# A change to a kernel

A Trainium2 kernel in raw Bass for eight cores. Each change is traced through the code before it is run; then its result is given, and at the end why.

## The inputs

From the reference program:

~~~python
kernel_name = 'mk_vit_tower_cls_d1_tok_img512_d41d87'
~~~

The reference program's inputs, by name, type and shape, before any split over the cores:

~~~text
x: float32 [16, 32, 32, 29]
cls_tok: float32 [1, 1, 512]
L0_tok_W: float32 [29, 512]
L0_attn_log_lambda: float32 [128]
L0_attn_B: float32 [128, 512]
L0_attn_C: float32 [512, 128]
L0_attn_log_dt: float32 []
L0_ffn_Wa: float32 [3, 160, 160]
L0_ffn_ba: float32 [3, 160]
L0_ffn_Ws: float32 [3, 160, 160]
L0_ffn_bs: float32 [3, 160]
~~~

## The kernel

This version passes the check below. Parts that the changes do not touch are left out, as marked.

~~~python
import math
from contextlib import ExitStack
import numpy as np
import concourse.bass as bass
from concourse import mybir
F32 = mybir.dt.float32
F32R = mybir.dt.float32r
BF16 = mybir.dt.bfloat16
I32 = mybir.dt.int32
ALU = mybir.AluOpType
ACT = mybir.ActivationFunctionType
AX = mybir.AxisListType
P = 128
CORES = 8
GROUP = 512
SLOTS = 128
SLOT_BASE = 2048.0
PASS = ((1, 2), (3,), (4,))
BLK = 32
NB = P // BLK
EPS = 1e-5
HALF = 0.5
ROW_CAP = 3e38
OPC_ADD, ALU_LO, OP_START, NIB_A = 25, 16, 10, 0
IN_OP = OP_START + OPC_ADD
X_OP = 80 + OPC_ADD
FIELDS, NIB = 4, 16
RESULT = 100
OUT_LO, RES_END = 128, 192
DELTA = 2 * NIB + 1
NFEAT = 9
PIPE_ROWS = 2 * NFEAT
KF = 64
GE = P + BLK
RW = GE + 2
MAGIC = 1.5 * 2.0 ** 23
C_IDENT, C_NTRI, C_SLOT, C_NIBW, C_HOT, C_VAR, C_ROW, C_ONE, C_END = np.cumsum(
    [0, P, P, SLOTS, FIELDS * NIB, NIB, 8, 1, 1]).tolist()
F_MAIN, F_MAIN_REM, F_REM_MAIN, F_REM, F_W3, F_B3, F_END = np.cumsum([0, 2 * P, 2 * BLK, 2 * P, P, 3 * BLK, 1]).tolist()
def position_table(seq_len, d_model):
    position = np.arange(seq_len, dtype=np.float32)[:, None]
    div_term = np.exp(np.arange(0, d_model, 2, dtype=np.float32) * (-math.log(10000.0) / d_model))
    pe = np.zeros((seq_len, d_model), dtype=np.float32)
    pe[:, 0::2] = np.sin(position * div_term)
    pe[:, 1::2] = np.cos(position * div_term)
    return pe
def constants(pe, batch):
# ... lines 48 to 52 left out
    k[:, C_NIBW:C_HOT] = np.tile(NIB - np.arange(NIB), FIELDS)
# ... lines 54 to 59 left out
def after(eng, sem, count):
    if count > 0:
        eng.wait_ge(sem, count)
def vit_layer(nc, x_rep, x_nat, bw, lam, consts, peT_in, pe, wc, cls, ffn, wf, out):
    BATCH, D = out.shape[0], out.shape[2]
    TOK = out.shape[1] - 1
    NS = P
    F = x_nat.shape[1]
    GT = GROUP
    TPG = GT // P
    TILES = TOK // P
    G = BATCH * TOK // GT
    HALVES = TILES // TPG
    DC = D // P
    RG = NS + BLK
    WARM, WARM_MORE, WARM_ON = 10, 4, (3, 4, 3, 3)
    assert D == 512 and F <= BLK - 1 and TILES == 2 * TPG
    def tiles(g):
        return TPG + 1 if g == 1 else TPG
    def tile0(g):
        return TPG * ((g - 1) // BATCH)
    def h_index(g, c):
        return c if g == 1 else 1 + TPG * (g - 1) + c
    def pass_of(g):
        return [g in groups for groups in PASS].index(True) + 1
    def whole(p):
        return slice(h_index(PASS[p - 1][0], 0), h_index(PASS[p - 1][-1], tiles(PASS[p - 1][-1]) - 1) + 1)
    def width(p):
        return whole(p).stop - whole(p).start
    def place(g, c):
        return h_index(g, c) - whole(pass_of(g)).start
    MAIN = len(PASS)
    MOST = width(1)
# ... lines 93 to 96 left out
    PASSES = MAIN + len(more)
    STORES = 3 * G + 1
    which = list(range(1, MAIN + 1)) + [p for n, p, j in more]
    def turns(n):
        return sum(len(PASS[p - 1]) for p in which[:n])
    ctx = ExitStack()
    with ctx:
        def sb(name, shape, dt=F32):
            return ctx.enter_context(nc.sbuf_tensor(name, shape, dt))
        def sem(name):
            return ctx.enter_context(nc.semaphore(name))
        BW = sb("BW", [P, DC, RG])
# ... lines 109 to 148 left out
        w_feat = sb("w_feat", [P, 8, P], F32R)
        xr = sb("xr", [P, G, GT])
        xT = sb("xT", [P, G, GT], F32R)
        x_in = sb("x_in", [P, G, TPG, F])
        q_prod = sb("q_prod", [P, TPG, F])
        eps_col = sb("eps_col", [P, 1])
        q_sum, ve1, sd1 = sb("q_sum", [P, TPG]), sb("ve1", [P, TPG]), sb("sd1", [P, TPG])
        rs1 = sb("rs1", [P, 4, TPG])
        state_in = sb("state_in", [P, 2, TPG, NS])
        stateT = sb("stateT", [P, 2, GT])
        ALL = 1 + TPG * G
        h1 = sb("h1", [P, ALL, D])
        o_sb = sb("o_sb", [P, ALL, D])
        h_sum, h_neg, h_sq = (sb(n, [P, ALL]) for n in ("h_sum", "h_neg", "h_sq"))
        ve2, sd2, thr = (sb(n, [P, TPG + 1]) for n in ("ve2", "sd2", "thr"))
        rs2 = sb("rs2", [P, 5, TPG + 1])
        out_scale, out_bias = sb("out_scale", [P, ALL]), sb("out_bias", [P, ALL])
        first_hit = sb("first_hit", [P, TPG + 1, FIELDS * NIB])
        hit_max, hit_pos = sb("hit_max", [P, TPG + 1, FIELDS]), sb("hit_pos", [P, TPG + 1, FIELDS])
        op_c, op_y = sb("op_c", [P, TPG + 1, 2]), sb("op_y", [P, TPG + 1, 2])
        either, pre = sb("either", [P, TPG + 1, 2]), sb("pre", [P, TPG + 1, 2])
        masks = sb("masks", [P, ALL, 2], F32R)
        feat = sb("feat", [P, TPG + 1, NFEAT], F32R)
        feat_rows = sb("feat_rows", [P, ALL, KF], F32R)
        active = sb("active", [P, ALL], BF16)
        active_sum = sb("active_sum", [P, ALL], BF16)
        slot_of = sb("slot_of", [P, ALL])
        over = sb("over", [P, MAIN])
        over_any = sb("over_any", [P, 1])
        over_flag = sb("over_flag", [P, 1], I32)
        slot_more = sb("slot_more", [P, MOST])
        sel = sb("sel", [P, 2, MOST, SLOTS], F32R)
        selT = sb("selT", [SLOTS, MOST, P], BF16)
        featT = sb("featT", [P, SLOTS], F32R)
        hid1 = sb("hid1", [P, 5, SLOTS])
        w3_of = sb("w3_of", [SLOTS, 3, RW])
        terms = sb("terms", [SLOTS, 3, GE + 1])
        res, res_up, res_int = sb("res", [SLOTS, 3]), sb("res_up", [SLOTS, 2]), sb("res_int", [SLOTS, 2])
        delta = sb("delta", [SLOTS, DELTA + 1], BF16)
        u_ps = ctx.enter_context(nc.psum_tensor("u_ps", [P, 6 * 512], F32))
        first = [u_ps[:, 512 * n:512 * (n + 1)] for n in range(6)]
        last = [ctx.enter_context(nc.psum_tensor(f"bank{n}", [P, 512], F32)) for n in range(6, 8)]
        bank = first[0:3] + [first[5], last[0]] + first[3:5] + last[1:2]
        ps_scan = bank[2]
        ps_h = bank[3:5]
        ps_cls = bank[5][0:SLOTS, 0:P]
        ps_sel = bank[7]
        ld_bw, ld_lam, ld_k, ld_wc, ld_ct, ld_cls, ld_ffn, ld_wf = (
            sem(n) for n in ("ld_bw", "ld_lam", "ld_k", "ld_wc", "ld_ct", "ld_cls", "ld_ffn", "ld_wf"))
        ld_peT = [sem(f"ld_peT{n}") for n in range(TILES // 2)]
        ld_pe = [sem(f"ld_pe{n}") for n in range(TILES // 2)]
        ld_xr = [sem(f"ld_xr{n}") for n in range(3)]
        ld_xn = [sem(f"ld_xn{n}") for n in range(3)]
        ones_ready, w_mean_ready, w_mean_sum, w_centred, r_ready, r_part, r_split = (
            sem(n) for n in ("ones_ready", "w_mean_ready", "w_mean_sum", "w_centred", "r_ready", "r_part", "r_split"))
        lam_exp, ld_step, clip_done, decay_exp, weight_ready, t_ready, room_left = (
            sem(n) for n in ("lam_exp", "ld_step", "clip_done", "decay_exp", "weight_ready", "t_ready", "room_left"))
        cls_step, cls_root, clsT_ready, cls_state, cls_ready = (
            sem(n) for n in ("cls_step", "cls_root", "clsT_ready", "cls_state", "cls_ready"))
        pe_proj, pe_copied, r_negated = sem("pe_proj"), sem("pe_copied"), sem("r_negated")
        w_hi, w_split, wf_hi, wf_split, rows_zeroed, bf_ready = (
            sem(n) for n in ("w_hi", "w_split", "wf_hi", "wf_split", "rows_zeroed", "bf_ready"))
        first_hi, first_split, x_hi, x_split, u_ready, w_doubled = (
            sem(n) for n in ("first_hi", "first_split", "x_hi", "x_split", "u_ready", "w_doubled"))
        var_made = sem("var_made")
        var_summed, var_shifted, ve1_ready, sd1_ready = (sem(n) for n in ("var_summed", "var_shifted", "ve1_ready", "sd1_ready"))
        root1 = [sem(f"root1_{n}") for n in range(4)]
        state_scaled, state_turned, stateT_ready = (sem(n) for n in ("state_scaled", "state_turned", "stateT_ready"))
        h_ready, h_added, h_centre, h_squared, ve2_ready, sd2_ready, scale_done, o_scaled = (
            sem(n) for n in ("h_ready", "h_added", "h_centre", "h_squared", "ve2_ready", "sd2_ready", "scale_done", "o_scaled"))
        root2 = [sem(f"root2_{n}") for n in range(5)]
        thr_ready, either_done, pre_done, row_capped, add_marked, masks_done, active_done, sum_done = (
            sem(n) for n in ("thr_ready", "either_done", "pre_done", "row_capped", "add_marked", "masks_done", "active_done", "sum_done"))
        hits_done, max_done, nib_done, op_step, op_done, op_hi, op_split, feat_done, rows_ready = (
            sem(n) for n in ("hits_done", "max_done", "nib_done", "op_step", "op_done", "op_hi", "op_split", "feat_done", "rows_ready"))
        slots_ready, slot_done, over_step, over_ready = (
            sem(n) for n in ("slots_ready", "slot_done", "over_step", "over_ready"))
        sel_ready, gather_ready, selT_ready, gather_copied, selT_copied = (
            sem(n) for n in ("sel_ready", "gather_ready", "selT_ready", "gather_copied", "selT_copied"))
        l1_ready, relu1, w3_ready, w3_copied, l2_ready = (
            sem(n) for n in ("l1_ready", "relu1", "w3_ready", "w3_copied", "l2_ready"))
        ffn_zeroed, b2_main, b2_ready = (sem(n) for n in ("ffn_zeroed", "b2_main", "b2_ready"))
        res_done, res_rounded, res_back, delta_ready, spread_ready, o_done = (
            sem(n) for n in ("res_done", "res_rounded", "res_back", "delta_ready", "spread_ready", "o_done"))
        o_stored, o_restored = sem("o_stored"), sem("o_restored")
        last_scaled, pads_zeroed = sem("last_scaled"), sem("pads_zeroed")
        block = ctx.enter_context(nc.Block())
        def ps_c(n):
            return bank[2 if n == MAIN else 6]
        def ps_hid(n):
            return bank[0 if n == MAIN else 5][:, 0:4 * SLOTS].rearrange("p (k n) -> p k n", k=4)
        def ps_h2(n):
            return bank[0 if n == MAIN else 5][0:SLOTS, 0:2 * RW].rearrange("p (q r) -> p q r", q=2)
        def ps_rest(n):
            return ps_c(n)[:, 2 * P:2 * P + SLOTS]
        def ps_w3(n):
            return bank[1 if n == MAIN else 0][0:SLOTS, 0:3 * RW]
        def u_first(c):
            return bank[(0, 1, 5, 6)[c]][:, 0:RG]
        def u_tile(c):
            return bank[c // 2][:, (c % 2) * RG:(c % 2 + 1) * RG]
        def ps_pe(k):
            return u_first(k) if k < TPG else bank[5 + k % 2][:, 0:RG]
        def own(g):
            return slice(h_index(g, 0), h_index(g, 0) + tiles(g))
        def rows_of(g):
            first = 1 + P * tile0(g)
            return out[(g - 1) % BATCH, first:first + GT, :].rearrange("(c p) d -> p c d", p=P)
        @block.sync
        def _(sp):
            def load_x(part, groups):
                a, b = groups
                sp.dma_start(xr[:, a:b, :], x_rep[:, a * GT:b * GT].rearrange("p (g n) -> p g n", n=GT)
                             ).then_inc(ld_xr[part], 16)
                sp.dma_start(x_in[:, a:b, :, :],
                             x_nat[a * GT:b * GT, :].rearrange("(g c p) f -> p g c f", p=P, c=TPG)).then_inc(ld_xn[part], 16)
            def load_peT(n):
                sp.dma_start(peT[:, 2 * n:2 * n + 2, :, :], peT_in[:, 2 * n:2 * n + 2, :, :]).then_inc(ld_peT[n], 16)
            def load_pe(n):
                sp.dma_start(pe_sb[:, 2 * n:2 * n + 2, :],
                             pe[2 * P * n:2 * P * (n + 1), :].rearrange("(c p) d -> p c d", p=P)).then_inc(ld_pe[n], 16)
            sp.dma_start(lam_sb[:, :], lam).then_inc(ld_lam, 16)
            sp.dma_start(BW[:, :, :], bw).then_inc(ld_bw, 16)
            load_peT(0)
            sp.dma_start(xr[:, 0, :], x_rep[:, 0:GT]).then_inc(ld_xr[0], 16)
            load_peT(1)
            sp.dma_start(W4, wc[:, 0:D]).then_inc(ld_wc, 16)
            sp.dma_start(cls_sb[:, :], cls).then_inc(ld_cls, 16)
            sp.dma_start(k_sb[:, :], consts).then_inc(ld_k, 16)
            sp.dma_start(x_in[:, 0, :, :], x_nat[0:GT, :].rearrange("(c p) f -> p c f", p=P)).then_inc(ld_xn[0], 16)
            sp.dma_start(CT, wc[:, D:2 * D]).then_inc(ld_ct, 16)
            load_x(1, (1, 2))
            sp.dma_start(wf_sb[:, :, :], wf).then_inc(ld_wf, 16)
            load_pe(0)
            load_peT(2)
            load_pe(1)
            load_peT(3)
            load_pe(2)
            load_pe(3)
            load_x(2, (2, G))
            def halves(a, b):
                return ffn[:, a:b].rearrange("p (m k) -> p m k", m=2)
            sp.dma_start(w2_of[:, :, 0:P], halves(F_MAIN, F_MAIN_REM)).then_inc(ld_ffn, 16)
            sp.dma_start(w2_of[:, :, P:GE], halves(F_MAIN_REM, F_REM_MAIN)).then_inc(ld_ffn, 16)
            sp.wait_ge(ffn_zeroed, 1)
            sp.dma_start(w2_low[:, :, 0:P], halves(F_REM_MAIN, F_REM)).then_inc(ld_ffn, 16)
            for k in range(4):
                r = slice(BLK * k, BLK * (k + 1))
                sp.dma_start(w2_low[r, k // 2, P:GE], ffn[r, F_REM + BLK * k:F_REM + BLK * (k + 1)]).then_inc(ld_ffn, 16)
            for m in range(2):
                row = slice(NFEAT * m + NFEAT - 1, NFEAT * (m + 1))
                for o, q in ((0, 0), (1, 1), (2, 1)):
                    main, low = F_W3 + BLK * q + 2 * o + m, F_W3 + 2 * BLK + 2 * o + m
                    r = slice(BLK * (2 * q + m), BLK * (2 * q + m + 1))
                    sp.dma_start(w3_rows[row, o, 0:P], ffn[:, main:main + 1].rearrange("p o -> o p"), allow_slow_non_contiguous=True
                                 ).then_inc(ld_ffn, 16)
                    sp.dma_start(w3_rows[row, o, P:GE], ffn[r, low:low + 1].rearrange("p o -> o p"), allow_slow_non_contiguous=True
                                 ).then_inc(ld_ffn, 16)
                sp.dma_start(w3_rows[row, :, GE:GE + 1], ffn[m:m + 5:2, F_B3:F_END].unsqueeze(0), allow_slow_non_contiguous=True).then_inc(ld_ffn, 16)
            def store(g, cols):
                sp.dma_start(rows_of(g)[:, :, cols], o_sb[:, h_index(g, 0):h_index(g, TPG), cols]).then_inc(o_stored, 16)
            for g in range(1, G):
                sp.wait_ge(o_scaled, g)
                store(g, slice(0, OUT_LO))
                store(g, slice(RES_END, D))
            sp.wait_ge(o_done, 1)
            sp.dma_start(out[:, 0, :], o_sb[0:BATCH, TPG, :]).then_inc(o_stored, 16)
            store(1, slice(OUT_LO, RES_END))
            store(2, slice(OUT_LO, RES_END))
            sp.wait_ge(o_scaled, G)
            sp.wait_ge(last_scaled, 1)
            store(G, slice(0, OUT_LO))
            store(G, slice(RES_END, D))
            sp.wait_ge(o_done, 2)
            store(3, slice(OUT_LO, RES_END))
            sp.wait_ge(over_ready, 1)
            again = sp.value_load(over_flag[0:1, 0:1], min_val=0, max_val=1)
            with sp.If(again > 0):
                sp.wait_ge(o_done, PASSES)
                for g in range(1, G):
                    sp.dma_start(rows_of(g)[:, :, OUT_LO:RES_END],
                                 o_sb[:, h_index(g, 0):h_index(g, TPG), OUT_LO:RES_END]).then_inc(o_restored, 16)
                sp.dma_start(out[:, 0, :], o_sb[0:BATCH, TPG, :]).then_inc(o_restored, 16)
                sp.wait_ge(o_restored, 16 * G)
            sp.wait_ge(o_done, MAIN)
            store(G, slice(OUT_LO, RES_END))
            sp.wait_ge(o_stored, 16 * STORES)
        @block.gpsimd
        def _(pool):
            g_ = nc.gpsimd
            g_.iota(t_row[:, :], pattern=[[1, TOK]], base=0, channel_multiplier=0,
                    allow_small_or_imprecise_dtypes=True).then_inc(t_ready, 1)
            g_.memset(ones_bf[:, :], 1.0)
            pool.wait_ge(ld_bw, 16)
            g_.tensor_copy(BW2[:, :, 0:NS], BW[:, :, 0:NS])
            g_.tensor_scalar(BW2[:, :, NS:RG], BW[:, :, NS:RG], 2.0, None, ALU.mult).then_inc(w_doubled, 1)
            g_.memset(w2_low[:, :, P:GE], 0.0)
            g_.memset(w3_rows[:, :, :], 0.0).then_inc(ffn_zeroed, 1)
            g_.memset(feat_rows[:, :, :].bitcast(F32), 0.0).then_inc(rows_zeroed, 1)
            pool.wait_ge(rows_zeroed, 1)
            def split_x(g):
                pool.wait_ge(ld_xr[min(g - 1, 2)], 16)
                g_.tensor_scalar(xT[:, g - 1, :], xr[:, g - 1, :], 1.0, None, ALU.mult).then_inc(x_hi, 1)
                pool.wait_ge(x_hi, g - 1)
                g_.tensor_tensor(xT[64:P, g - 1, :], xr[64:P, g - 1, :], xT[64:P, g - 1, :].bitcast(F32), ALU.subtract
                                 ).then_inc(x_split, 1)
                pool.wait_ge(x_split, g - 1)
            pool.wait_ge(state_scaled, 1)
            split_x(2)
            pool.wait_ge(ld_k, 16)
            g_.tensor_copy(ntri_bf[:, :], k_sb[:, C_NTRI:C_SLOT]).then_inc(bf_ready, 1)
            pool.wait_ge(bf_ready, 1)
            pool.wait_ge(wf_hi, 1)
            r = slice(BLK, KF)
            g_.tensor_tensor(w_feat[r, :, :], wf_sb[r, :, :], w_feat[r, :, :].bitcast(F32), ALU.subtract).then_inc(wf_split, 1)
            pool.wait_ge(wf_split, 1)
            r = slice(0, KF)
            g_.tensor_copy(b2_rows[r, 0:P], w_feat[r, 5, :].bitcast(F32))
            g_.memset(b2_rows[r, GE + 1:RW].bitcast(F32), 0.0)
            g_.tensor_copy(b2_rows[r, GE:GE + 1], k_sb[0:KF, C_ONE:C_END])
            g_.tensor_tensor(b2_rows[r, P:GE], w_feat[r, 7, 0:BLK].bitcast(F32), w_feat[r, 7, BLK:2 * BLK].bitcast(F32), ALU.add
                             ).then_inc(b2_ready, 1)
            for g in range(1, G + 1):
                if g + 2 <= G:
                    split_x(g + 2)
                nt, T, mine = tiles(g), slice(0, tiles(g)), own(g)
                pool.wait_ge(h_centre, g)
                g_.tensor_tensor(op_c[:, T, :], h1[:, mine, X_OP:X_OP + 2], h_neg[:, mine].unsqueeze(2).to_broadcast([P, nt, 2]), ALU.add
                                 ).then_inc(op_step, 1)
                pool.wait_ge(op_step, g)
                pool.wait_ge(root2[4], g)
                g_.tensor_tensor(op_y[:, T, :], op_c[:, T, :], rs2[:, 4, T].unsqueeze(2).to_broadcast([P, nt, 2]), ALU.mult
                                 ).then_inc(op_done, 1)
                pool.wait_ge(op_done, g)
                after(pool, rows_ready, g - 1)
                g_.tensor_copy(feat[:, T, 4:8:2], op_y[:, T, :]).then_inc(op_hi, 1)
                pool.wait_ge(op_hi, g)
                g_.tensor_tensor(feat[:, T, 5:8:2], op_y[:, T, :], feat[:, T, 4:8:2].bitcast(F32), ALU.subtract).then_inc(op_split, 1)
                g_.tensor_scalar(out_scale[:, mine], rs2[:, 4, T], 1.0, None, ALU.add)
                g_.tensor_tensor(out_bias[:, mine], h_neg[:, mine], rs2[:, 4, T], ALU.mult).then_inc(scale_done, 1)
                if g < G:
                    pool.wait_ge(slot_done, g)
                    for c in range(nt):
                        ins = g_.tensor_scalar(sel[:, pass_of(g) % 2, place(g, c), :], slot_no, slot_of[:, h_index(g, c):h_index(g, c) + 1], None, ALU.is_equal)
                    ins.then_inc(sel_ready, 1)
        @block.scalar
        def _(act):
            a = nc.scalar
            act.wait_ge(ld_lam, 16)
            a.activation(lam_sb[:, 0:2 + NS], lam_sb[:, 0:2 + NS], ACT.Exp).then_inc(lam_exp, 1)
            for n in range(HALVES):
                mine = slice(TPG * n, TPG * (n + 1))
                act.wait_ge(clip_done, 2 * n + 1)
                a.activation(weight[:, mine, :], weight[:, mine, :], ACT.Exp).then_inc(decay_exp, 1)
                act.wait_ge(clip_done, 2 * n + 2)
                a.activation(ratio[:, GT * n:GT * (n + 1)], ratio[:, GT * n:GT * (n + 1)], ACT.Exp, scale=-1.0).then_inc(decay_exp, 1)
            act.wait_ge(ld_xr[0], 16)
            a.copy(xT[:, 0, :], xr[:, 0, :]).then_inc(first_hi, 1)
            act.wait_ge(ones_ready, 1)
            a.activation(root_of_one[:, :], mean_ones[:, 0:1], ACT.Sqrt)
            def copy_pe(k):
                if k < TPG:
                    act.wait_ge(state_scaled, TPG)
                else:
                    act.wait_ge(pe_proj, k - TPG + 1)
                a.copy(pe_u[:, k, :], ps_pe(k)).then_inc(pe_copied, 1)
            def sqrt1(g):
                act.wait_ge(ve1_ready, g)
                a.activation(sd1[:, :], ve1[:, :], ACT.Sqrt).then_inc(sd1_ready, 1)
            def sqrt2(g):
                act.wait_ge(h_squared, h_index(g, tiles(g) - 1) + 1)
                after(act, thr_ready, g - 1)
                a.activation(sd2[:, 0:tiles(g)], h_sq[:, own(g)], ACT.Sqrt, bias=eps_col[:, 0:1], scale=1.0 / D ** 3).then_inc(sd2_ready, 1)
            def square(g, c):
                i = h_index(g, c)
                act.wait_ge(h_added, i + 1)
                a.activation(o_sb[:, i, :], h1[:, i, :], ACT.Square, bias=h_sum[:, i:i + 1], scale=-float(D), accum_out=h_sq[:, i:i + 1]
                             ).then_inc(h_squared, 1)
            def scale_out(g, which):
                act.wait_ge(scale_done, g)
                for c in which:
                    i = h_index(g, c)
                    ins = a.activation(o_sb[:, i, :], h1[:, i, :], ACT.Identity, bias=out_bias[:, i:i + 1], scale=out_scale[:, i:i + 1])
                if which[-1] == tiles(g) - 1 or g == G:
                    ins.then_inc(o_scaled, 1)
            def copy_gather(n):
                act.wait_ge(gather_ready, n)
                a.copy(featT[0:KF, :], ps_c(n)[0:KF, P:P + SLOTS]).then_inc(gather_copied, 1)
            def hidden1(n):
                act.wait_ge(l1_ready, n)
                a.activation(hid1[:, 0:4, :], ps_hid(n), ACT.Relu).then_inc(relu1, 1)
                a.activation(hid1[:, 4, :], ps_rest(n), ACT.Relu).then_inc(relu1, 1)
            def copy_w3(n):
                act.wait_ge(w3_ready, n)
                after(act, res_done, n - 1)
                a.copy(w3_of[:, :, :], ps_w3(n).rearrange("p (o r) -> p o r", o=3)).then_inc(w3_copied, 1)
            def copy_selT(n, p, part):
                act.wait_ge(selT_ready, turns(n - 1) + part + 1)
                after(act, spread_ready, n - 1)
                first = part * (width(p) - TPG)
                if part == 0 and p == 1:
                    a.copy(selT[:, TPG, :], ps_cls)
                a.copy(selT[:, first:first + TPG, :], ps_sel[0:SLOTS, :].rearrange("p (c t) -> p c t", t=P)).then_inc(selT_copied, 1)
            act.wait_ge(cls_step, 3)
            a.activation(cls_sd[:, :], cls_ve[:, :], ACT.Sqrt).then_inc(cls_root, 1)
            sqrt1(1)
            for k in range(TPG):
                copy_pe(k)
            act.wait_ge(ld_wf, 16)
            a.copy(w_feat[0:KF, :, :], wf_sb[:, :, :]).then_inc(wf_hi, 1)
            for s in range(G + 1):
                g, e = s + 1, s + 2
                if s == 0:
                    square(g, 0)
                    sqrt1(e)
                    square(g, 1)
                    square(g, 2)
                    square(g, 3)
                    copy_pe(TPG)
                    copy_pe(TPG + 1)
                    square(g, TPG)
                    sqrt2(g)
                    copy_pe(TPG + 2)
                    copy_pe(TPG + 3)
                    scale_out(g, range(TPG))
                    sqrt1(e + 1)
                    scale_out(g, range(TPG, tiles(g)))
                elif s == 1:
                    square(g, 0)
                    square(g, 1)
                    copy_selT(1, 1, 0)
                    square(g, 2)
                    square(g, 3)
                    sqrt2(g)
                    scale_out(g, range(TPG - 1))
                    sqrt1(e + 1)
                    scale_out(g, range(TPG - 1, TPG))
                elif s == 2:
                    square(g, 0)
                    square(g, 1)
                    copy_gather(1)
                    copy_selT(1, 1, 1)
                    square(g, 2)
                    hidden1(1)
                    square(g, 3)
                    sqrt2(g)
                    copy_w3(1)
                    scale_out(g, range(tiles(g)))
                elif s == 3:
                    square(g, 0)
                    copy_gather(2)
                    square(g, 1)
                    square(g, 2)
                    square(g, 3)
                    sqrt2(g)
                    copy_w3(2)
                    copy_selT(2, 2, 0)
                    scale_out(g, range(2))
                else:
                    copy_gather(3)
                    hidden1(3)
                    copy_w3(3)
                    copy_selT(3, 3, 0)
            act.wait_ge(over_ready, 1)
            again = act.value_load(over_flag[0:1, 0:1], min_val=0, max_val=1)
            with act.If(again > 0):
                for n, p, j in more:
                    copy_gather(n)
                    copy_selT(n, p, 0)
                    hidden1(n)
                    copy_w3(n)
                    if len(PASS[p - 1]) > 1:
                        copy_selT(n, p, 1)
            act.nop()
        @block.vector
        def _(dve):
            v = nc.vector
            v.memset(mean_ones[:, :], 1.0 / D).then_inc(ones_ready, 1)
            for tile in (w_feat, b2_rows, featT):
                ins = v.memset(tile[KF:P].bitcast(F32), 0.0)
            ins.then_inc(pads_zeroed, 1)
            v.memset(eps_col[:, :], EPS)
            v.memset(ones_row[:, :], 1.0)
            v.memset(feat[:, :, NFEAT - 1:NFEAT].bitcast(F32), 1.0)
            dve.wait_ge(lam_exp, 1)
            v.tensor_scalar(log_decay[:, :], lam_sb[:, 0:2 + NS], lam_sb[:, 1:2], -1.0, ALU.mult, ALU.mult).then_inc(ld_step, 1)
            v.tensor_scalar(rate[:, :], lam_sb[:, 0:1], lam_sb[:, 1:2], 0.0, ALU.mult, ALU.max).then_inc(ld_step, 1)
            dve.wait_ge(ld_step, 2)
            v.tensor_scalar(log_decay[:, :], log_decay[:, :], 0.0, None, ALU.min).then_inc(ld_step, 1)
            def clip(n):
                for c in range(TPG * n, TPG * (n + 1)):
                    ins = v.tensor_scalar(weight[:, c, :], log_decay[:, 2:2 + NS], t_col[:, c:c + 1], -30.0, ALU.mult, ALU.max)
                ins.then_inc(clip_done, 1)
            def clip_turned(n):
                cols = slice(GT * n, GT * (n + 1))
                v.tensor_scalar(ratio[:, cols], t_row[:, cols], log_decay[:, 0:1], 30.0, ALU.mult, ALU.add).then_inc(room_left, 1)
                dve.wait_ge(room_left, n + 1)
                v.tensor_scalar(ratio[:, cols], ratio[:, cols], rate[:, 0:1], 0.0, ALU.min, ALU.max).then_inc(clip_done, 1)
            dve.wait_ge(ld_step, 3)
            clip(0)
            dve.wait_ge(t_ready, 1)
            clip_turned(0)
            dve.wait_ge(w_mean_ready, 1)
            v.reduce_sum(w_mean[:, :], bank[6][:, 0:DC * BLK].rearrange("p (c f) -> p f c", c=DC), axis=AX.X).then_inc(w_mean_sum, 1)
            dve.wait_ge(w_mean_sum, 1)
            v.tensor_tensor(W4T[:, :, :, :], BW[:, :, NS:RG].unsqueeze(2).to_broadcast([P, DC, NB, BLK]),
                            w_mean[:, :].unsqueeze(1).unsqueeze(1).to_broadcast([P, DC, NB, BLK]), ALU.subtract
                            ).then_inc(w_centred, 1)
            clip(1)
            clip_turned(1)
            dve.wait_ge(decay_exp, 1)
            v.tensor_scalar(weight[:, 0:TPG, :], weight[:, 0:TPG, :], 1e6, 1.0, ALU.mult, ALU.min).then_inc(weight_ready, 1)
            dve.wait_ge(decay_exp, 3)
            v.tensor_scalar(weight[:, TPG:TILES, :], weight[:, TPG:TILES, :], 1e6, 1.0, ALU.mult, ALU.min).then_inc(weight_ready, 1)
            dve.wait_ge(r_ready, 1)
            v.tensor_copy(r_x[:, :], bank[2][:, 0:RG]).then_inc(r_part, 1)
            dve.wait_ge(r_part, 1)
            for r in (slice(BLK, 2 * BLK), slice(3 * BLK, P)):
                v.tensor_tensor(r_x[r, :], bank[2][r, 0:RG], r_x[r, :].bitcast(F32), ALU.subtract).then_inc(r_split, 1)
            dve.wait_ge(first_hi, 1)
            v.tensor_tensor(xT[64:P, 0, :], xr[64:P, 0, :], xT[64:P, 0, :].bitcast(F32), ALU.subtract).then_inc(first_split, 1)
            def cls_mean():
                dve.wait_ge(ld_cls, 16)
                v.bn_stats(cls_st[:, :], cls_sb[:, 0:D]).then_inc(cls_step, 1)
                dve.wait_ge(cls_step, 1)
                v.bn_aggr(cls_mv[:, :], cls_st[:, :]).then_inc(cls_step, 1)
                dve.wait_ge(cls_step, 2)
                v.tensor_scalar(clsT[:, :], cls_sb[:, D:D + DC], cls_mv[:, 0:1], None, ALU.subtract).then_inc(clsT_ready, 1)
                v.tensor_scalar(cls_ve[:, :], cls_mv[:, 1:2], EPS, None, ALU.add).then_inc(cls_step, 1)
            def cls_norm(k):
                if k == 0:
                    dve.wait_ge(cls_root, 1)
                    v.reciprocal(cls_r[:, 0:1], cls_sd[:, :]).then_inc(cls_step, 1)
                elif k == 1:
                    dve.wait_ge(cls_step, 4)
                    v.tensor_tensor(cls_r[:, 1:2], cls_r[:, 0:1], cls_r[:, 0:1], ALU.mult).then_inc(cls_step, 1)
                elif k == 2:
                    dve.wait_ge(cls_step, 5)
                    v.scalar_tensor_tensor(cls_r[:, 2:3], cls_r[:, 1:2], -0.5, cls_ve[:, :], ALU.mult, ALU.mult).then_inc(cls_step, 1)
                else:
                    dve.wait_ge(cls_step, 6)
                    v.scalar_tensor_tensor(cls_r[:, 3:4], cls_r[:, 2:3], 1.5, cls_r[:, 0:1], ALU.add, ALU.mult).then_inc(cls_step, 1)
            def cls_carry():
                dve.wait_ge(cls_step, 7)
                dve.wait_ge(cls_state, 1)
                v.tensor_tensor(carry_cls[:, :], bank[7][:, 0:1], cls_r[:, 3:4], ALU.mult).then_inc(cls_step, 1)
            def cls_spread():
                dve.wait_ge(cls_step, 8)
                v.tensor_copy(stateT_cls[:, :], carry_cls[:, 0:1].to_broadcast([P, P])).then_inc(cls_ready, 1)
            def u_var(g):
                dve.wait_ge(u_ready, g)
                dve.wait_ge(ld_xn[min(g - 1, 2)], 16)
                if g == 1:
                    u_of_x = u_ps[:, :].rearrange("p (b n) -> p b n", b=2)[:, :, 0:1024].rearrange("p b (k r) -> p b k r", k=2)
                else:
                    u_of_x = u_ps[:, 0:1024].rearrange("p (b n) -> p b n", b=2)[:, :, 0:2 * RG].rearrange("p b (k r) -> p b k r", k=2)
                v.tensor_tensor(q_prod[:, :, :].rearrange("p (b k) f -> p b k f", b=2), u_of_x[:, :, :, NS:NS + F],
                                x_in[:, g - 1, :, :].rearrange("p (b k) f -> p b k f", b=2), ALU.mult).then_inc(var_made, 1)
            def u_var_sum(g):
                dve.wait_ge(var_made, g)
                v.reduce_sum(q_sum[:, :], q_prod[:, :, :], axis=AX.X).then_inc(var_summed, 1)
            def u_var_pe(g):
                t0 = tile0(g)
                dve.wait_ge(var_summed, g)
                v.scalar_tensor_tensor(ve1[:, :], q_sum[:, :], 1.0 / D, var_pe[:, t0:t0 + TPG], ALU.mult, ALU.add).then_inc(var_shifted, 1)
            def u_var_eps(g):
                dve.wait_ge(var_shifted, g)
                v.tensor_scalar(ve1[:, :], ve1[:, :], 0.0, EPS, ALU.max, ALU.add).then_inc(ve1_ready, 1)
            def newton(k, sems, n, t, sd, ve, nt):
                if k:
                    dve.wait_ge(sems[k - 1], n)
                if k == 0:
                    ins = v.reciprocal(t[:, 0, 0:nt], sd)
                elif k == 1:
                    ins = v.tensor_tensor(t[:, 1, 0:nt], t[:, 0, 0:nt], t[:, 0, 0:nt], ALU.mult)
                elif k == 2:
                    ins = v.scalar_tensor_tensor(t[:, 2, 0:nt], t[:, 1, 0:nt], -0.5, ve, ALU.mult, ALU.mult)
                else:
                    ins = v.scalar_tensor_tensor(t[:, 3, 0:nt], t[:, 2, 0:nt], 1.5, t[:, 0, 0:nt], ALU.add, ALU.mult)
                ins.then_inc(sems[k], 1)
            def newton1(k, g):
                if k == 0:
                    dve.wait_ge(sd1_ready, g)
                newton(k, root1, g, rs1, sd1[:, :], ve1[:, :], TPG)
            def threshold(g):
                nt, T, mine = tiles(g), slice(0, tiles(g)), own(g)
                dve.wait_ge(sd2_ready, g)
                after(dve, scale_done, g - 1)
                v.reciprocal(rs2[:, 0, T], sd2[:, T]).then_inc(root2[0], 1)
                dve.wait_ge(root2[0], g)
# ... lines 639 to 645 left out
            def refine(g, k):
                T = slice(0, tiles(g))
                if k == 0:
                    v.scalar_tensor_tensor(rs2[:, 3, T], rs2[:, 1, T], -1.0 / HALF, rs2[:, 0, T], ALU.mult, ALU.mult).then_inc(root2[3], 1)
                else:
                    dve.wait_ge(root2[3], g)
                    v.scalar_tensor_tensor(rs2[:, 4, T], rs2[:, 3, T], 1.5, rs2[:, 0, T], ALU.add, ALU.mult).then_inc(root2[4], 1)
            def weigh_marks(g):
                nt, T, mine = tiles(g), slice(0, tiles(g)), own(g)
                dve.wait_ge(h_added, h_index(g, nt - 1) + 1)
                v.tensor_tensor(either[:, T, :], h1[:, mine, 1:2].to_broadcast([P, nt, 2]), h1[:, mine, 1:3], ALU.max).then_inc(either_done, 1)
                dve.wait_ge(either_done, g)
                v.tensor_tensor(pre[:, T, :], either[:, T, :], h1[:, mine, 0:1].to_broadcast([P, nt, 2]), ALU.min).then_inc(pre_done, 1)
                if nt > TPG:
                    dve.wait_ge(pre_done, g)
                    v.tensor_tensor(pre[:, TPG, :], pre[:, TPG, :], row_cap.to_broadcast([P, 2]), ALU.min).then_inc(row_capped, 1)
            def u_scale(g, c):
                if c == 0:
                    dve.wait_ge(root1[3], g)
                    after(dve, state_turned, TPG * (g - 2))
                ins = v.scalar_tensor_tensor(state_in[:, g % 2, c, :], (u_first(c) if g == 1 else u_tile(c))[:, 0:NS], rs1[:, 3, c:c + 1],
                                             weight[:, tile0(g) + c, :], ALU.mult, ALU.mult)
                ins.then_inc(state_scaled, 1)
# ... lines 669 to 684 left out
            def h_add(g, c):
                i = h_index(g, c)
                dve.wait_ge(h_ready, i + 1)
                base = pe_sb[:, tile0(g) + c, :] if c < TPG else cls_sb[:, 0:D]
                if c < TPG:
                    dve.wait_ge(ld_pe[(tile0(g) + c) // 2], 16)
                v.scalar_tensor_tensor(h1[:, i, :], ps_h[i % 2][:, :], 1.0, base, ALU.mult, ALU.add,
                                       accum_out=h_sum[:, i:i + 1]).then_inc(h_added, 1)
            def h_eps(g):
                dve.wait_ge(h_squared, h_index(g, tiles(g) - 1) + 1)
                v.tensor_scalar(ve2[:, 0:tiles(g)], h_sq[:, own(g)], 1.0 / D ** 3, EPS, ALU.mult, ALU.add).then_inc(ve2_ready, 1)
                v.tensor_scalar(h_neg[:, own(g)], h_sum[:, own(g)], -1.0 / D, None, ALU.mult).then_inc(h_centre, 1)
            def mark_active(g):
                nt, T, mine = tiles(g), slice(0, tiles(g)), own(g)
                def hits(c):
                    return v.scalar_tensor_tensor(first_hit[:, c, :], h1[:, h_index(g, c), ALU_LO:ALU_LO + FIELDS * NIB],
                                                  thr[:, c:c + 1], nib_w, ALU.is_gt, ALU.mult)
# ... lines 702 to 744 left out
            def number_slots(g):
                nt = tiles(g)
                dve.wait_ge(slots_ready, g)
                v.scalar_tensor_tensor(slot_of[:, own(g)], active[:, own(g)], SLOT_BASE, ps_sel[:, 0:nt], ALU.mult, ALU.add
                                       ).then_inc(slot_done, 1)
                p = pass_of(g)
                if g == PASS[p - 1][-1]:
                    v.tensor_scalar(over[:, p - 1:p], ps_sel[:, 16:17], float(SLOTS), None, ALU.is_gt).then_inc(over_step, 1)
            def select_last():
                dve.wait_ge(slot_done, G)
                dve.wait_ge(gather_ready, MAIN - 2)
                dve.wait_ge(selT_ready, turns(MAIN - 2))
                for c in range(TPG):
                    i = h_index(G, c)
                    ins = v.tensor_scalar(sel[:, MAIN % 2, place(G, c), :], slot_no, slot_of[:, i:i + 1], None, ALU.is_equal)
                ins.then_inc(sel_ready, 1)
            def select_more(n, p):
                dve.wait_ge(slot_done, G + n - MAIN)
                dve.wait_ge(gather_ready, n - 1)
                dve.wait_ge(selT_ready, turns(n - 1))
                for c in range(width(p)):
                    ins = v.tensor_scalar(sel[:, n % 2, c, :], slot_no, slot_more[:, c:c + 1], None, ALU.is_equal)
                ins.then_inc(sel_ready, 1)
            def scale_last(which):
                dve.wait_ge(scale_done, G)
                for c in which:
                    i = h_index(G, c)
                    ins = v.tensor_scalar(o_sb[:, i, :], h1[:, i, :], out_scale[:, i:i + 1], out_bias[:, i:i + 1], ALU.mult, ALU.add)
                ins.then_inc(last_scaled, 1)
            def any_over():
                dve.wait_ge(over_step, MAIN)
                v.reduce_max(over_any[:, :], over[:, :], axis=AX.X).then_inc(over_step, 1)
                dve.wait_ge(over_step, MAIN + 1)
                v.tensor_copy(over_flag[:, :], over_any[:, :]).then_inc(over_ready, 1)
            def relu_here(n):
                dve.wait_ge(l1_ready, n)
                v.tensor_scalar(hid1[:, 0:4, :], ps_hid(n), 0.0, None, ALU.max).then_inc(relu1, 1)
                v.tensor_scalar(hid1[:, 4, :], ps_rest(n), 0.0, None, ALU.max).then_inc(relu1, 1)
            def result(n, k):
                def dot(o, q):
                    return v.scalar_tensor_tensor(terms[:, o, :], ps_h2(n)[:, q, 0:GE + 1], 0.0, w3_of[:, o, 0:GE + 1], ALU.max, ALU.mult,
                                                  accum_out=res[:, o:o + 1])
# ... lines 787 to 806 left out
            def add_result(n, p):
                nt = width(p)
                dve.wait_ge(spread_ready, n)
                dve.wait_ge(o_scaled, PASS[p - 1][-1])
                if p == MAIN:
                    dve.wait_ge(last_scaled, 1)
                cols = o_sb[:, whole(p), OUT_LO:OUT_LO + DELTA]
                v.scalar_tensor_tensor(cols, ps_c(n)[:, 0:nt * DELTA].rearrange("p (c k) -> p c k", k=DELTA), 2.0, cols,
                                       ALU.mult, ALU.add).then_inc(o_done, 1)
# ... lines 816 to 973 left out
            def project_pe(k):
                pe_.wait_ge(w_doubled, 1)
                pe_.wait_ge(ld_peT[k // 2], 16)
                if k >= TPG:
                    pe_.wait_ge(pe_copied, max(k - 1, TPG))
                for c in range(DC):
                    ins = t.matmul(ps_pe(k), peT[:, k, c, :], BW2[:, c, :], start=(c == 0), stop=(c == DC - 1 and k >= TPG))
                if k >= TPG:
                    ins.then_inc(pe_proj, 1)
            def embed_first(c):
                if c == 0:
                    pe_.wait_ge(first_split, 1)
                    pe_.wait_ge(r_split, 2)
                ins = t.matmul(u_first(c), xT[:, 0, c * P:(c + 1) * P], r_x[:, :], start=False, stop=True)
                if c == TPG - 1:
                    ins.then_inc(u_ready, 1)
            def embed(g, c):
                if c == 0:
                    pe_.wait_ge(x_split, g - 1)
                    pe_.wait_ge(state_scaled, TPG * (g - 1))
                pe_.wait_ge(pe_copied, tile0(g) + c + 1)
                t.matmul(u_tile(c), ident, pe_u[:, tile0(g) + c, :], start=True, stop=False)
                if g == 2:
                    t.matmul(u_tile(c), xT[:, 0, c * P:(c + 1) * P], r_neg[:, :], start=False, stop=False)
                ins = t.matmul(u_tile(c), xT[:, g - 1, c * P:(c + 1) * P], r_x[:, :], start=False, stop=True)
                if c == TPG - 1:
                    ins.then_inc(u_ready, 1)
            def scan(g):
                after(pe_, stateT_ready, 2 * (g - 1))
                for c in range(TPG):
                    pe_.wait_ge(state_scaled, TPG * (g - 1) + c + 1)
                    t.transpose(ps_scan[:, c * P:(c + 1) * P], state_in[:, g % 2, c, :], ident).then_inc(state_turned, 1)
            def hidden(g, c):
                i = h_index(g, c)
                if c < TPG:
                    pe_.wait_ge(stateT_ready, 2 * (g - 1) + 2 * c // TPG + 1)
                after(pe_, h_added, i - 1)
                if c < TPG:
                    t.matmul(ps_h[i % 2][:, :], xT[:, g - 1, c * P:(c + 1) * P], w_x[:, :], start=True, stop=False)
                    t.matmul(ps_h[i % 2][:, :], stateT[:, g % 2, c * P:(c + 1) * P], CT, start=False, stop=True
                             ).then_inc(h_ready, 1)
                else:
                    pe_.wait_ge(cls_ready, 1)
                    t.matmul(ps_h[i % 2][:, :], stateT_cls[:, :], CT, start=True, stop=True).then_inc(h_ready, 1)
            def keep_busy(n):
                pe_.wait_ge(h_added, h_index(G, TPG) - 1)
                for _ in range(n):
                    t.matmul(ps_h[h_index(G, TPG) % 2][:, :], xT[:, G - 1, 0:P], w_x[:, :], start=True, stop=True)
            def fill(i, n):
                pe_.wait_ge(h_added, i - 1)
                for _ in range(n):
                    t.matmul(ps_h[i % 2][:, 0:P], mean_ones[:, :], mean_ones[:, :], start=True, stop=True)
            def count(g):
                nt, mine = tiles(g), own(g)
                pe_.wait_ge(bf_ready, 1)
                pe_.wait_ge(sum_done, g)
                after(pe_, selT_copied, g - 1)
                t.matmul(ps_sel[:, 0:nt], ntri_bf[:, :], active[:, mine], start=True, stop=False)
                t.matmul(ps_sel[:, 0:nt], ones_bf[:, :], active_sum[:, mine], start=False, stop=True)
                t.matmul(ps_sel[:, 16:17], ones_bf[:, :], active_sum[:, mine.stop - 1:mine.stop], start=True, stop=True
                         ).then_inc(slots_ready, 1)
            def gather_tiles(n, p, c0, c1):
                first = whole(p).start
                for c in range(c0, c1):
                    ins = t.matmul(ps_c(n)[0:KF, P:P + SLOTS], feat_rows[:, first + c, :], sel[:, n % 2, c, :],
                                   start=(c == 0), stop=(c == width(p) - 1))
                if c1 == width(p):
                    ins.then_inc(gather_ready, 1)
            def gather_group(g):
                p = pass_of(g)
                pe_.wait_ge(rows_ready, g)
                pe_.wait_ge(sel_ready, g)
                if g == 1:
                    pe_.wait_ge(pe_copied, TILES)
                elif g == 3:
                    pe_.wait_ge(o_done, 1)
                elif g == 4:
                    pe_.wait_ge(stateT_ready, 2 * G)
                gather_tiles(p, p, place(g, 0), place(g, 0) + tiles(g))
            def turn_selection(n, p, part):
                after(pe_, selT_copied, turns(n - 1) + part)
                first = part * (width(p) - TPG)
                if part == 0 and p == 1:
                    t.transpose(ps_cls, sel[:, n % 2, TPG, :].bitcast(F32), ident)
                for c in range(TPG):
                    ins = t.transpose(ps_sel[0:SLOTS, c * P:(c + 1) * P], sel[:, n % 2, first + c, :].bitcast(F32), ident)
                ins.then_inc(selT_ready, 1)
            def layer1(n):
                pe_.wait_ge(gather_copied, n)
                if n != MAIN:
                    pe_.wait_ge(selT_copied, turns(n - 1) + 1 if which[n - 1] == 1 else turns(n - 1))
                for k in range(4):
                    t.matmul(ps_hid(n)[:, k, :], w_feat[:, k, :], featT[:, :], start=True, stop=True)
                t.matmul(ps_rest(n), w_feat[:, 4, :], featT[:, :], start=True, stop=True).then_inc(l1_ready, 1)
            def pick_w3(n):
                pe_.wait_ge(state_scaled, TPG * G)
                t.matmul(ps_w3(n), featT[:, :].bitcast(F32), w3_rows[:, :, :].rearrange("p o r -> p (o r)"),
                         start=True, stop=True).then_inc(w3_ready, 1)
            def layer2(n):
                pe_.wait_ge(relu1, 2 * n)
                for q in range(2):
                    t.matmul(ps_h2(n)[:, q, :], featT[:, :], b2_rows[:, :], start=True, stop=False)
                    for m in range(2):
                        t.matmul(ps_h2(n)[:, q, 0:GE], hid1[:, 2 * q + m, :], w2_of[:, m, :], start=False, stop=False)
                    ins = t.matmul(ps_h2(n)[:, q, 0:GE], hid1[:, 4, :], w2_low[:, q, :], start=False, stop=True)
                ins.then_inc(l2_ready, 1)
            def spread(n, p):
                pe_.wait_ge(delta_ready, n)
                pe_.wait_ge(selT_copied, turns(n))
                for c in range(width(p)):
                    ins = t.matmul(ps_c(n)[:, c * DELTA:(c + 1) * DELTA], selT[:, c, :], delta[:, 0:DELTA], start=True, stop=True)
                ins.then_inc(spread_ready, 1)
# ... lines 1086 to 1090 left out
            def warm_on(k):
                for _ in range(WARM_ON[k]):
                    t.matmul(ps_h[0][:, 0:P], mean_ones[:, :], mean_ones[:, :], start=True, stop=True)
# ... lines 1094 to 1234 left out
def kernel(x, cls_tok, L0_tok_W, L0_attn_log_lambda, L0_attn_B, L0_attn_C, L0_attn_log_dt,
# ... lines 1236 to 1242 left out
    W, B, C = np.asarray(L0_tok_W), np.asarray(L0_attn_B), np.asarray(L0_attn_C)
    cls_row = np.asarray(cls_tok).reshape(-1)
    D, NS = W.shape[1], B.shape[0]
    DC = D // P
    def chunks(a):
        return a.T.reshape(DC, P, -1).transpose(1, 0, 2)
# ... lines 1249 to 1258 left out
    shared = {
# ... lines 1260 to 1264 left out
        "wc": np.concatenate([np.tile(W_pad, (NB, 1)), C.T], axis=1),
        "cls": np.concatenate([np.tile(cls_row[None, :], (P, 1)), cls_row.reshape(DC, P).T], axis=1),
# ... lines 1267 to 1271 left out
    for c in range(CORES):
# ... lines 1273 to 1276 left out
        maps.append(dict(x_rep=np.tile(x_pad, (NB, 1)), x_nat=x_nat, **shared))
    names = ("x_rep", "x_nat", "bw", "lam", "consts", "peT", "pe", "wc", "cls", "ffn", "wf")
    args = [nc.dram_tensor(f"in_{n}", maps[0][n].shape, F32, kind="ExternalInput").ap() for n in names]
    out = nc.dram_tensor("out", (share, tok + 1, D), F32, kind="ExternalOutput").ap()
# ... lines 1281 to 1284 left out
~~~

## The check

Each version is built for the chip and then run in the instruction-level simulator with its race detector on. The run must end, and the outputs must be finite and agree with the reference within bounds. A version can fail by a data race, a semaphore race, a deadlock, NaN or inf, wrong values, a read of memory that it has not written, or a refusal by the build. The simulator fills memory that was never written with NaN and refuses most reads of bytes that still belong to an earlier tile.

## Change 1, to the kernel above

~~~diff
--- before.py
+++ after.py
@@ -346,15 +346,17 @@
             g_.memset(w3_rows[:, :, :], 0.0).then_inc(ffn_zeroed, 1)
             g_.memset(feat_rows[:, :, :].bitcast(F32), 0.0).then_inc(rows_zeroed, 1)
             pool.wait_ge(rows_zeroed, 1)
-            def split_x(g):
+            def split_high(g):
                 pool.wait_ge(ld_xr[min(g - 1, 2)], 16)
                 g_.tensor_scalar(xT[:, g - 1, :], xr[:, g - 1, :], 1.0, None, ALU.mult).then_inc(x_hi, 1)
+            def split_low(g):
                 pool.wait_ge(x_hi, g - 1)
                 g_.tensor_tensor(xT[64:P, g - 1, :], xr[64:P, g - 1, :], xT[64:P, g - 1, :].bitcast(F32), ALU.subtract
                                  ).then_inc(x_split, 1)
                 pool.wait_ge(x_split, g - 1)
             pool.wait_ge(state_scaled, 1)
-            split_x(2)
+            split_high(2)
+            split_low(2)
             pool.wait_ge(ld_k, 16)
             g_.tensor_copy(ntri_bf[:, :], k_sb[:, C_NTRI:C_SLOT]).then_inc(bf_ready, 1)
             pool.wait_ge(bf_ready, 1)
@@ -370,7 +372,9 @@
                              ).then_inc(b2_ready, 1)
             for g in range(1, G + 1):
                 if g + 2 <= G:
-                    split_x(g + 2)
+                    split_high(g + 2)
+                    if g > 1:
+                        split_low(g + 2)
                 nt, T, mine = tiles(g), slice(0, tiles(g)), own(g)
                 pool.wait_ge(h_centre, g)
                 g_.tensor_tensor(op_c[:, T, :], h1[:, mine, X_OP:X_OP + 2], h_neg[:, mine].unsqueeze(2).to_broadcast([P, nt, 2]), ALU.add
@@ -386,6 +390,9 @@
                 g_.tensor_tensor(feat[:, T, 5:8:2], op_y[:, T, :], feat[:, T, 4:8:2].bitcast(F32), ALU.subtract).then_inc(op_split, 1)
                 g_.tensor_scalar(out_scale[:, mine], rs2[:, 4, T], 1.0, None, ALU.add)
                 g_.tensor_tensor(out_bias[:, mine], h_neg[:, mine], rs2[:, 4, T], ALU.mult).then_inc(scale_done, 1)
+                if g == 1:
+                    pool.wait_ge(scale_done, g)
+                    split_low(3)
                 if g < G:
                     pool.wait_ge(slot_done, g)
                     for c in range(nt):
~~~

### Trace

1. The diff, hunk by hunk.
 - Hunk 1 cuts `split_x` into `split_high` (reads `xr`, writes `xT`, increments `x_hi`) and `split_low` (rewrites `xT[64:P]`, increments `x_split`). Group 2 calls both back to back.
 - Hunk 2, at the head of the GpSimd group loop: `split_high(g + 2)` always, `split_low(g + 2)` only for `g > 1`.
 - Hunk 3, after the `scale_done` increment of trip 1: a GpSimd wait on `scale_done`, then `split_low(3)`. No shape, bank or allocation changes.

2. Sizes. `TILES == 2 * TPG` with TPG = 512 / 128 = 4 gives TILES = 8 and TOK = 1024. G = BATCH * 1024 / 512. The stores and `PASS = ((1, 2), (3,), (4,))` name groups 1 to 4, so G = 4 and BATCH = 2. `tile0(3)` is 4 * (2 // 2) = 4. The calls are therefore group 2 before the loop, group 3 in trip 1 and group 4 in trip 2. Trips 3 and 4 fail `g + 2 <= G`.

3. Are the counts still right?
 - Group 2 raises `x_hi` to 1 and waits for 1, then raises `x_split` to 1 and waits for 1.
 - Trip 1 first raises `x_hi` to 2. Later `split_low(3)` waits for `x_hi` 2, raises `x_split` to 2 and waits for 2.
 - Trip 2 raises `x_hi` to 3, waits for 3, raises `x_split` to 3 and waits for 3.

 The high part of group 4 is issued after the low part of group 3, so `x_hi` 2 can only mean groups 2 and 3. Group 3 is never split twice, because trip 1 skips the early call. One engine increments each semaphore, and no wait can be met by a different group's increment.

4. Is the low part ordered behind the high part on the eight Q7 cores? The Trainium skill's GPSIMD page warns that consecutive Pool instructions are no barrier between cores and that a semaphore wait is needed. `pool.wait_ge(x_hi, g - 1)` stands directly before the subtraction, so the rewrite of `xT[64:P, 2, :]` follows the completed high write. The operands are the old ones: SBUF only, all starting at partition 64. `xr` was awaited through `ld_xr[2]` in `split_high(3)`, earlier on the same queue, and the load is not repeated.

5. Can anything read group 3's `xT` between its high and low parts? That window is now much longer.
 - `embed(3, 0)` has `pe_.wait_ge(x_split, g - 1)`, which is 2, and only the delayed low part supplies that value.
 - `embed(3, 1..3)` follow on the same queue.
 - `hidden(3, c)` reads `xT[:, 2, ...]` after `stateT_ready` 5 or 6. The state of group 3 is scaled from `u_tile` with `rs1` of group 3, whose chain begins at `u_ready` 3, so `embed(3)` comes first.
 - `keep_busy` reads group G = 4, not group 3.

 No printed reader can see the unsplit rows. The recur lines are left out.

6. Does the added `pool.wait_ge(scale_done, g)` block? In trip 1 it wants 1, and the `out_bias` multiply just above it on the same queue increments it. That multiply waits for nothing later. The wait finishes by itself and in fact adds ordering.

7. Is some old wait lost to the instructions that now come earlier? `op_c`, `op_y`, `feat`, `out_scale` and `out_bias` touch none of `xr` or `xT`, and each has its own wait (`h_centre`, `root2[4]`, `op_step`, `op_done`, `op_hi`). The removed early wait on `x_split` 2 protected only `xT`. The `sel` writes after `slot_done` are independent as well.

8. Is there a cycle? This is the real suspicion. `x_split` 2 now needs `h_centre` 1 and `root2[4]` 1. The other Pool waits between the high and the low part are on Pool's own results, since `after(pool, rows_ready, 0)` emits nothing. So `embed(3)` on TensorE now follows five tiles of group 1: `h_eps(1)` waits for `h_squared` 5, and `square(1, 4)` waits for `h_added` 5, from `hidden(1, 4)`. If TensorE or VectorE issues a wait on group 3 before its part of that chain, both stop.

9. ScalarE, trip s = 0: `square(1, 0)`, `sqrt1(2)`, squares 1 to 3, `copy_pe(4)`, `copy_pe(5)`, `square(1, 4)`, `sqrt2(1)`, `copy_pe(6)`, `copy_pe(7)`, `scale_out(1, 0..3)`, `sqrt1(3)`. The first instruction that needs group 3's embedding is `sqrt1(3)`, and `scale_out` has already waited for `scale_done` 1 there. ScalarE closes no cycle.

10. TensorE. `embed(3, c)` waits for `pe_copied` 5 + c. Tiles 2 and 3 need counts 7 and 8, from copies that ScalarE makes after `sqrt2(1)`, which itself needs `h_squared` 5. So in the passing order `hidden(1, 4)` already stands before `embed(3, 2)`, or the passing version would hang. For `embed(3, 0)` and `embed(3, 1)`, counts 5 and 6 come before `square(1, 4)`, so the printed lines do not force this order. Both also stand behind `state_scaled` 8, that is, all of group 2's scaling. The issue loop is left out. A cycle remains possible if one of these two tiles is issued ahead of `hidden(1, 4)`.

11. VectorE. `u_var(3)` waits for `u_ready` 3, which needs `pe_copied` 8 and hence `sqrt2(1)`. `h_add(1, 4)` must already precede it. `h_eps(1)`, `threshold(1)` and `refine(1, 1)` become ready with `h_squared` 5 and `sd2_ready` 1, before the last two copies that `u_ready` 3 needs. Dependencies favour the safe order, and so does the ScalarE order with `sqrt1(3)` behind `scale_out(1)`. The VectorE loop is left out, so this is not proved.

12. Does a wait of group 1 later than `scale_done` matter? `slot_done` 1 needs `count(1)` on TensorE, which may well stand behind `embed(3)`. `split_low(3)` is placed before `pool.wait_ge(slot_done, g)`, so that edge cannot close a loop. In trip 2 both parts of group 4 still run before `h_centre` 2, as they did, though behind the same `slot_done` 1 as before.

13. Weighing. Counts, core ordering and readers close. The riskiest new access is the late rewrite of `xT[64:P, 2, :]`. It is closed before by `pool.wait_ge(x_hi, g - 1)` and after by the `x_split` wait in `embed`. The one remaining fault would be a deadlock, if left-out issue loops put group 3's embedding ahead of group 1's last tile or refinement. The printed ScalarE order and the copy counts point the other way. The forecast is a pass, with a deadlock as the alternative.

Verdict before the run: it passes the check (chance of passing: 73 in 100).

### Result

The version passed the check. It also gave the right result on a Trainium2 chip.

## Why change 1 passed

A near version failed with a data race:

~~~text
RaceCondition: Serialization hazard (Pool instruction with Q7 core 4 reading SBUF partitions 64-79 then Pool instruction with Q7 core 0 reading SBUF partitions 64-79): the earlier instruction is Pool instruction #27 and engine Pool is only synchronized with Pool instructions through #24 when the current instruction issues; two Q7 cores both reading, or both writing, the same 16 SBUF partitions at the same time can corrupt data and hang the Pool engine (seen on trn2 hardware). Make the Pool engine wait for the earlier instruction's completion before it issues the current one.
Earlier instruction:
[cut]
~~~

From that version to this one:

~~~diff
--- before.py
+++ after.py
@@ -392,4 +392,5 @@
                 g_.tensor_tensor(out_bias[:, mine], h_neg[:, mine], rs2[:, 4, T], ALU.mult).then_inc(scale_done, 1)
                 if g == 1:
+                    pool.wait_ge(scale_done, g)
                     split_low(3)
                 if g < G:
~~~

The place most likely to break is `split_low(3)`, now placed after `feat`, `out_scale` and `out_bias`. Those operands start at partition 0, while `xT[64:P, 2, :]` starts at 64. Pool cores are counted from the operand's start partition, so core 0 of the subtraction reads partitions 64-79, which core 4 of the earlier instructions reads. Different tensors do not make this safe: the message states that two cores reading the same 16 partitions at the same time can corrupt data and hang the engine.

In the original, the subtraction directly followed the instruction that raises `x_hi`, so `pool.wait_ge(x_hi, g - 1)` finished Pool's earlier work. Group 3's `x_hi` wait now reaches no further than the high part, issued long before. The near version lacked only `pool.wait_ge(scale_done, g)` and raced. Its "#24" and "#27" fit the code: after the `op_hi` wait come the `feat` subtraction, `out_scale` and `out_bias`, so #27 is likely `out_bias`.

The added wait holds Pool until `out_bias` completes on all eight cores; the skill gives each Q7 strict FIFO order, so the two instructions before it are finished too. The closing `x_split` wait protects the `sel` writes. The rule comes from the message.

The trace in hindsight. The forecast was right, but the risk that the near version hit was not closed. Step 6 decided it without seeing why: it asked whether the `scale_done` wait blocks, and said that it "adds ordering" without naming what needs that order.

Step 7, "protected only `xT`", is false: the `x_split` wait also kept `op_c`, starting at partition 0, off cores still serving partitions from 64. Its "The `sel` writes after `slot_done` are independent as well" passes over the same hazard: they start at partition 0 and now directly follow `split_low(3)`, so they need a Pool wait that covers it.

Step 13, "closed before by `pool.wait_ge(x_hi, g - 1)`", is false as far as the cores go: that wait orders the rewrite behind the high part, but the near version has it and raced, so `scale_done` is what closes the core hazard. "The one remaining fault would be a deadlock" is false likewise.

Step 4 gave the start at 64 but tested only the high part. Steps 10 and 11 rested on left-out issue loops; the pass settles that deadlock doubt.

To carry over. When a Pool instruction whose operands start at another partition is moved among other Pool instructions, check that a Pool wait covers completion of its new predecessors, even where they share no tensor: a wait on its own data's producer may no longer reach them.
